# A change to a kernel

A Trainium2 kernel in raw Bass. Each change is traced through the code before it is run; then its result is given, and at the end why.

## The inputs

The reference program's inputs, by name, type and shape:

~~~text
x: float32 [8, 100, 256]
ctx_512: float32 [8, 361, 128]
L0_attn_Wk: float32 [256, 256]
L0_attn_bk: float32 [256]
L0_attn_Wv: float32 [256, 1024]
L0_attn_bv: float32 [1024]
L0_attn_Wf: float32 [1024, 256]
L0_attn_bf: float32 [256]
L0_xattn_Wq: float32 [256, 256]
L0_xattn_bq: float32 [256]
L0_xattn_Wk: float32 [128, 256]
L0_xattn_bk: float32 [256]
L0_xattn_Wv: float32 [128, 256]
L0_xattn_bv: float32 [256]
L0_ffn_W_shared: float32 [256, 256]
L0_ffn_b_shared: float32 [256]
L0_ffn_W_experts: float32 [8, 256, 256]
L0_ffn_b_experts: float32 [8, 256]
L0_ffn_W_router: float32 [8, 256]
L0_ffn_b_router: float32 [8]
L1_attn_w_qkv: float32 [768, 256]
L1_attn_w_proj: float32 [256, 256]
L1_attn_b_proj: float32 [256]
L1_xattn_Wq: float32 [256, 256]
L1_xattn_bq: float32 [256]
L1_xattn_Wk: float32 [128, 256]
L1_xattn_bk: float32 [256]
L1_xattn_Wv: float32 [128, 256]
L1_xattn_bv: float32 [256]
L1_xattn_Wo: float32 [256, 256]
L1_xattn_bo: float32 [256]
L1_ffn_centroids: float32 [8, 256]
L1_ffn_routing_bias: float32 [8]
L1_ffn_Wfc_r: float32 [8, 1024, 256]
L1_ffn_Wproj_r: float32 [8, 256, 1024]
L1_ffn_Wfc_sh: float32 [2, 1024, 256]
L1_ffn_Wproj_sh: float32 [2, 256, 1024]
L2_attn_w_qkv: float32 [256, 768]
L2_attn_b_qkv: float32 [768]
L2_attn_w_proj: float32 [256, 256]
L2_attn_b_proj: float32 [256]
L2_xattn_Wq: float32 [256, 1024]
L2_xattn_Wk: float32 [128, 1024]
L2_xattn_Wv: float32 [128, 1024]
L2_xattn_Wo: float32 [1024, 256]
L2_xattn_bo: float32 [256]
L2_ffn_w1_w: float32 [1024, 256]
L2_ffn_w1_s: float32 [1024]
L2_ffn_w2_w: float32 [1024, 256]
L2_ffn_w2_s: float32 [1024]
L2_ffn_h1_w: float32 [1024, 1024]
L2_ffn_h1_s: float32 [1024]
L2_ffn_h2_w: float32 [1024, 1024]
L2_ffn_h2_s: float32 [1024]
L2_ffn_w3_w: float32 [256, 1024]
L2_ffn_w3_s: float32 [256]
L3_attn_Wq: float32 [256, 256]
L3_attn_Wk: float32 [256, 64]
L3_attn_Wv: float32 [256, 64]
L3_attn_Wo: float32 [256, 256]
L3_xattn_Wq: float32 [256, 256]
L3_xattn_Wkv: float32 [512, 128]
L3_xattn_Wo: float32 [256, 256]
L3_ffn_gru_w_ih: float32 [3072, 256]
L3_ffn_gru_w_hh: float32 [3072, 1024]
L3_ffn_expr_w: float32 [1024, 256]
L3_ffn_ctx_w: float32 [1024, 256]
L3_ffn_ctx_b: float32 [1024]
L3_ffn_gate_w: float32 [8, 512, 256]
L3_ffn_up_w: float32 [8, 512, 256]
L3_ffn_down_w: float32 [8, 256, 512]
L3_ffn_shared_gate_w: float32 [512, 256]
L3_ffn_shared_up_w: float32 [512, 256]
L3_ffn_shared_down_w: float32 [256, 512]
~~~

## The kernel

This version passes the check below. Parts that the changes do not touch are left out, as marked.

~~~python
from contextlib import ExitStack, contextmanager
import numpy as np
import concourse.bass as bass
from concourse import mybir
F32 = mybir.dt.float32
I32 = mybir.dt.int32
ACT = mybir.ActivationFunctionType
ALU = mybir.AluOpType
AX = mybir.AxisListType.X
B, S, D, E = 8, 100, 256, 8
T = B * S
P = 128
C = D // P
NK, KR, KC = 361, 121, 3
NKP = KR * KC
CTX = 128
H = 16
HD = D // H
# ... lines 19 to 22 left out
HALF = T // 2
# ... lines 24 to 38 left out
WA, WA_N = packing(
# ... lines 40 to 45 left out
WB, WB_N = packing(
# ... lines 47 to 49 left out
WC, WC_N = packing(
# ... lines 51 to 55 left out
AT_WORK = 21500
# ... lines 57 to 65 left out
KINDS = dict(A=("first", "whole", "mixture", "turned", "cross"), B=("causal", "wide"), C=("band", "cross"))
# ... lines 67 to 72 left out
WB_USED = WB["r_bv"][0]
SMALL_LOADS = 10
PAIR_TILES = (T * 2 + E * (P - 1)) // P
TWO_HALVES = [(0, 0), (1, 0), (0, 1), (1, 1)] + [(f, half) for f in range(2, 8) for half in range(2)]
class Count:
    def __init__(self, eng, sems):
        self.eng, self.sems = eng, sems
        self.before, self.now = dict(d_evac=2, a_evac=2), {}
        self.lap, self.per, self.parity = None, {}, {"d": 0, "a": 0}
    def add(self, key, n=1):
        self.now[key] = self.now.get(key, 0) + n
        return self.now[key]
    def got(self, key):
        return self.now.get(key, 0)
    def value(self, key, n):
        value = self.before.get(key, 0) + n
# ... lines 89 to 92 left out
    def wait(self, key, n):
        self.eng.wait_ge(self.sems[key], self.value(key, n))
# ... lines 95 to 109 left out
def build(nc, dram, out):
    with ExitStack() as ctx:
        def sb(name, shape):
            return ctx.enter_context(nc.sbuf_tensor(name, shape, F32))
# ... lines 114 to 117 left out
        XNT = sb("XNT", [P, C, T])
        const = sb("const_sb", [P, CONST_N])
        arena = sb("arena", [P, ARENA])
# ... lines 121 to 124 left out
        small = sb("small", [S, 16, B, E])
        cent = sb("cent", [P, C * E])
# ... lines 127 to 130 left out
        rbias = sb("rbias", [S, E])
        banks = ctx.enter_context(nc.psum_tensor("banks", [P, 8, 512], F32))
        turned = scratch("turned", (B, D * S))
# ... lines 134 to 152 left out
        h0T = arena[:, AT_WORK:AT_WORK + 6400].rearrange("p (f t) -> p f t", f=8)
# ... lines 154 to 164 left out
        def block_of(at_, *dims):
            n_ = int(np.prod(dims))
            names_ = "abc"[:len(dims)]
            a = arena[:, at_:at_ + n_]
            return a if len(dims) == 1 else a.rearrange("p (%s) -> p %s" % (" ".join(names_), " ".join(names_)), **dict(zip(names_[:-1], dims)))
# ... lines 170 to 172 left out
        up_w = [block_of(a_, 2, 1024) for a_ in up_at[0]]
# ... lines 174 to 176 left out
        down_w = [block_of(a_, 8, D) for a_ in down_at[0]]
# ... lines 178 to 272 left out
        def room(n, start=None):
            nonlocal at
            if start is not None:
                at = start
            a = arena[:, at:at + n]
            at += n
            return a
# ... lines 280 to 289 left out
        mem = dict(A=common(WA_USED))
        here = mem["A"]
        here["ctx"] = room(B * NKP).rearrange("p (b k) -> p b k", b=B)
        here["vX"] = room(2 * KC * 512).rearrange("p (u c n) -> p u c n", u=2, c=KC)
        shared_at = at
        here["kS"] = room(4 * T).rearrange("p (c t) -> p c t", c=4)
        here["vA"] = room(2 * 1024).rearrange("p (u n) -> p u n", u=2)
# ... lines 297 to 303 stand in the diff
        gT = room(2 * S).rearrange("p (g s) -> p g s", g=2)
        f_b4 = room(D)
# ... lines 306 to 316 stand in the diff
        here["ctx"] = room(B * NKP, WB_USED).rearrange("p (b k) -> p b k", b=B)
        vbv = room(D)
        xbo_row = room(D)[0:1]
# ... lines 320 to 359 left out
        sem = {name: ctx.enter_context(nc.semaphore(name)) for name in names}
        block = ctx.enter_context(nc.Block())
        RING = {"d": 4, "a": 6}
        MARK = {}
# ... lines 364 to 370 left out
        def before(table, ph, i, own=0):
# ... lines 372 to 382 left out
        def columns_of(b, n=1):
            return slice(b * S, (b + n) * S)
# ... lines 385 to 388 left out
        def out_lag(kind):
            return 0 if kind == "mixture" else 2 if kind in ("turned", "first") else 1
        def unit_of(key):
            e, k = UNIT[key]
            return banks[:, 6 + e, :], "m_full%d" % e, "m_evac%d" % e, k
        def stored(i):
            return 16 * (i // 2 + 1)
        def drain_units(i, r):
# ... lines 397 to 402 stand in the diff
        def strip(j):
            return slice(32 * j, 32 * j + 32)
# ... lines 405 to 413 left out
        def _(pe):
            n = Count(pe, sem)
            def open_unit(ring):
                n.wait(ring + "_evac", n.got(ring + "_evac") - 1)
                bank = RING[ring] + n.parity[ring]
                n.parity[ring] ^= 1
                return banks[:, bank, :], n.add(ring + "_evac")
            def evacuated(ring, unit=None):
                n.wait(ring + "_evac", n.got(ring + "_evac") if unit is None else unit)
            def full(ring, last):
                last.then_inc(sem[ring + "_full"], 1)
                n.add(ring + "_full")
# ... lines 426 to 431 left out
            def tokens(ring, parts, cols, bias=None):
                u, k = open_unit(ring)
                for i, (a, b) in enumerate(parts):
                    last = nc.tensor.matmul(u[0:S, 0:cols], a, b, start=i == 0, stop=bias is None and i == len(parts) - 1)
                if bias is not None:
                    last = nc.tensor.matmul(u[0:S, 0:cols], ones[0:1, 0:S], bias, start=False, stop=True)
                full(ring, last)
                return k
            passed = {}
            def wait(name, value):
                if passed.get(name, 0) < value:
                    pe.wait_ge(sem[name], value)
                    passed[name] = value
            opened, ring, held = [0, 0], [1], []
            def open_m(*key):
                assert key not in UNIT, key
                e = 1 - held[0] if held else 1 - ring[0]
                ring[0] = e
                if opened[e]:
                    wait("m_evac%d" % e, opened[e])
                opened[e] += 1
                UNIT[key] = e, opened[e]
                return banks[:, 6 + e, :], "m_full%d" % e
            def need(*key):
                _, _, evac, value = unit_of(key)
                wait(evac, value)
# ... lines 458 to 471 left out
            def group_work(ph, i, r):
# ... lines 473 to 528 left out
                if (i, r) == next_at(ph):
                    turn_group(ph, len(KINDS[ph]), 0)
            def drain_unit(m):
                i, q = m // 6, m % 6
                u, full_ = open_m("C", "xw", i, q)
# ... lines 534 to 539 stand in the diff
                nc.tensor.matmul(u[:, 0:NK], w[:, c * P:(c + 1) * P], mem[ph]["ctx"][:, i % B, 0:NK], start=True, stop=True
                                 ).then_inc(sem[full_], 1)
            def values_of(ph, i, half):
                if kind_of(ph, i) == "whole":
                    w, keys = wa("x_wv").rearrange("p (h e) -> p h e", h=H), [slice(*e) for e in EXACT]
                else:
                    w = (wa("y_wv") if ph == "A" else wc("x_wv")).rearrange("p (h e) -> p h e", h=H)[:, :, 0:HD]
# ... lines 547 to 649 left out
                            last = nc.tensor.matmul(banks[0:S, 4 + jj, columns_of(c)], k_, q_, start=True, stop=True, skip_group_check=True)
                last.then_inc(sem["t_full"], 1)
# ... lines 652 to 657 stand in the diff
                for k in range(4):
                    for e in range(2):
# ... lines 660 to 663 left out
                u, full_ = open_m(ph, "sum", i, half)
# ... lines 665 to 709 left out
            def out_product(ph, i):
# ... lines 711 to 724 left out
                elif kind == "first":
                    wait("gelu", 2 * b + 2)
# ... lines 727 to 790 left out
                    nc.tensor.matmul(w[0:EXACT[c][1] - EXACT[c][0], :], mem[ph]["ctx"][:, j % B, slice(*EXACT[c])],
                                     wb("x_wv")[:, 512 * half:512 * half + 512], start=True, stop=True).then_inc(sem[full_], 1)
# ... lines 793 to 811 left out
            def stream(ph):
                for i in range(-3, items_of(ph) + 2):
                    if i == (-1 if ph == "C" else -3):
                        wait("set_done", 1 + "ABC".index(ph))
                    now, then = kind_of(ph, i), kind_of(ph, i + 1)
                    past, later = kind_of(ph, i - 1), kind_of(ph, i + 2)
                    if ph == "A" and later == "whole":
                        wait("l_wa", 32)
                        wait("l_ctxs", 16)
# ... lines 821 to 825 left out
                    for r in range(4):
# ... lines 827 to 845 left out
                        if units[:1] == [0]:
                            wait("l_gru", 16)
                            need(ph, "xT", len(KINDS[ph]), 0, 1)
                        if now == "cross":
# ... lines 850 to 855 stand in the diff
                            keys_of(ph, i + 2, r - 1)
                        if now == "cross":
# ... lines 858 to 892 left out
            def turn_rest(ph):
                wait("ln", norms_before(ph, len(KINDS[ph]), 1) + 1)
# ... lines 895 to 897 left out
            def all_features(ring, parts, half):
                u, k = open_unit(ring)
                for i, (w, x) in enumerate(parts):
                    last = nc.tensor.matmul(u[:, 0:HALF], w, x[:, half * HALF:(half + 1) * HALF],
                                            start=i == 0, stop=i == len(parts) - 1)
                full(ring, last)
                return k
# ... lines 905 to 917 stand in the diff
                return n.value("a_full", k)
            def sort_pairs(stage):
                pe.wait_ge(sem["picked"], stage + 1)
                u, _ = open_unit("d")
# ... lines 922 to 928 left out
            def turn_pairs(stage, t):
# ... lines 930 to 933 left out
                if t >= 2:
                    pe.wait_ge(sem["xt_evac"], stage * PAIR_TILES + t - 1)
# ... lines 936 to 939 left out
            def pairs_ready(stage, t):
                pe.wait_ge(sem["xt_evac"], stage * PAIR_TILES + t + 1)
# ... lines 942 to 954 left out
            def pairs_down(t, k):
                evacuated("a", k)
                pe.wait_ge(sem["l_down%d" % (t % 3)], load_of(0, t))
                u, k = open_unit("d")
                for f in range(8):
                    last = nc.tensor.matmul(u[:, 0:D], pair_h[:, t % 2, f, :], down_w[t % 3][:, f, :], start=f == 0, stop=f == 7)
                full("d", last)
# ... lines 962 to 978 stand in the diff
            RING["a"] = 2
            for t in range(PAIR_TILES + 1):
                if t + 1 < PAIR_TILES:
                    turn_pairs(0, t + 1)
                if t < PAIR_TILES:
# ... lines 984 to 987 left out
            pe.wait_ge(sem["l_up%d" % shared_slot], load_of(0, PAIR_TILES))
            features(up_w[shared_slot], range(16))
            evacuated("a")
# ... lines 991 to 996 stand in the diff
                if q == 2:
                    turn_rest("B")
                all_features("a", [(w1[:, kk, f * P:(f + 1) * P], XNT[:, kk, :]) for kk in range(C)], half)
                all_features("d", [(w2[:, kk, f * P:(f + 1) * P], XNT[:, kk, :]) for kk in range(C)], half)
            evacuated("d")
            MARK["slots"] = []
# ... lines 1003 to 1014 left out
            pe.wait_ge(sem["l_ctxs"], 48)
# ... lines 1016 to 1018 left out
            def token_products(i, w, units):
                rows = min(P, T - i * P)
                for q in range(units):
                    ring = "ad"[q % 2]
# ... lines 1023 to 1060 left out
            def step_of(i, turned):
                pe.wait_ge(sem["h_turned"], turned + 1)
                gates(i, 0, (0, 1, 2, 3), opens=True)
                gates(i, 1, (0, 1), opens=True)
                pe.wait_ge(sem["h_turned"], turned + 2)
# ... lines 1066 to 1131 left out
        def _(act):
# ... lines 1133 to 1139 left out
            def evac(dst, rows, cols, func=ACT.Copy, scale=1.0):
                nc.scalar.activation(dst, like(dst, take()[0:rows, 0:cols]), func, scale=scale).then_inc(sem["a_evac"], 1)
            def taken(*key):
                u, full_, evac_, value = unit_of(key)
                act.wait_ge(sem[full_], value)
                return u, evac_
            def evacuate(dst, rows, cols, *key, func=ACT.Copy, bias=0.0, scale=1.0):
                u, evac_ = taken(*key)
                nc.scalar.activation(dst, u[0:rows, 0:cols], func, bias=bias, scale=scale).then_inc(sem[evac_], 1)
            def group_work(ph, i, r):
                qA = mem[ph].get("qA")
                for s, kind in enumerate(KINDS[ph]):
                    for g in range(2):
# ... lines 1153 to 1157 left out
                        if kind == "band" and (at_, r) == (0, 3):
                            u, evac_ = taken(ph, s, g, "v")
# ... lines 1160 to 1199 left out
                if (i, r) == next_at(ph):
                    for kk in range(C):
                        u, evac_ = taken(ph, "xT", len(KINDS[ph]), 0, kk)
# ... lines 1203 to 1214 left out
            def values_of(ph, i, half):
                lo, hi, rows = ((0, 2, 120), (2, 3, KR))[half]
                u, evac_ = taken(ph, "vX", i, half)
# ... lines 1218 to 1268 left out
            def stream(ph):
                nc.scalar.preload_act_table(ACT.Exp)
                for i in range(-3, items_of(ph) + 2):
                    if i == (-1 if ph == "C" else -3):
                        act.wait_ge(sem["set_done"], 1 + "ABC".index(ph))
                    now, then = kind_of(ph, i), kind_of(ph, i + 1)
# ... lines 1275 to 1279 left out
                    for r in range(4):
# ... lines 1281 to 1292 left out
                        if now == "cross":
                            exponentials(ph, i, 2 * r + 1)
# ... lines 1295 to 1300 stand in the diff
                            nc.scalar.activation(XNT[:, :, columns_of(b)], u[:, 0:2 * S].rearrange("p (c q) -> p c q", c=C), ACT.Copy
                                                 ).then_inc(sem[evac_], 1)
                        if kind_of(ph, i - 2) == "turned" and r == 1:
                            u, evac_ = taken(ph, "oR", i - 2)
                            b = (i - 2) % B
                            nc.scalar.activation(XNT[:, :, columns_of(b)], u[:, 0:2 * S].rearrange("p (c q) -> p c q", c=C), ACT.Copy
                                                 ).then_inc(sem[evac_], 1)
# ... lines 1308 to 1310 left out
                        if past == "first" and r in (1, 2):
                            half = r - 1
                            act.wait_ge(sem["divided"], 2 * (i - 1) + half + 1)
                            for c in range(4 * half, 4 * half + 4):
# ... lines 1315 to 1321 stand in the diff
                            wide_step(ph, i, r, 1)
            evacuate(causalT[:, :], S, S, "A", "causalT")
            stream("A")
            def turned_rest():
                for b in range(4, B):
                    evac(XNT[:, :, b * S:(b + 1) * S], P, 2 * S)
# ... lines 1328 to 1339 stand in the diff
            RING["a"] = 2
            for t in range(PAIR_TILES):
                for half in range(2):
                    evac(pair_h[:, t % 2, 4 * half:4 * half + 4, :].rearrange("p f t -> p (f t)"), P, 512, ACT.Gelu)
            RING["a"] = 6
            features(range(16))
# ... lines 1346 to 1349 left out
            for q, (f, half) in enumerate(TWO_HALVES):
# ... lines 1351 to 1355 left out
                nc.scalar.activation(silu2[:, q % 2, :], u[:, 0:HALF], ACT.Silu, scale=s2[:, 0, f:f + 1]
                                     ).then_inc(sem["a_evac"], 1)
            for i in range(16):
                dst = h1T if i < 8 else h0T
                for half in range(2):
                    u = take()
                    nc.scalar.activation(dst[:, i % 8, half * HALF:(half + 1) * HALF], u[:, 0:HALF], ACT.Gelu,
                                         scale=s2[:, 2 + i // 8, i % 8:i % 8 + 1]).then_inc(sem["a_evac"], 1)
# ... lines 1364 to 1385 left out
            def gated_features(i):
# ... lines 1387 to 1389 left out
                nc.scalar.activation(silu3[:, i % 2, :], u[:, 0:HALF], ACT.Silu).then_inc(sem["a_evac"], 1)
            for i in range(8):
                gated_features(i)
            for t in range(PAIR_TILES):
# ... lines 1394 to 1397 left out
                if t == 14:
                    n.wait("gate_d", n.add("gate_d"))
                    nc.scalar.activation(small[:, 12, :, 0], small[:, 11, :, 0], ACT.Exp).then_inc(sem["gate_e"], 1)
                    n.add("gate_e")
        @block.vector
        def _(dve):
            n = Count(dve, sem)
            steps = [0]
            def step(ins):
                steps[0] += 1
                ins.then_inc(sem["v_step"], 1)
                dve.wait_ge(sem["v_step"], steps[0])
# ... lines 1410 to 1430 left out
            def emptied(last):
                last.then_inc(sem["d_evac"], 1)
            def own():
                n.wait("d_evac", n.got("d_evac"))
            def kernel_rows(u, chunks, width=S):
                return u[:, 0:chunks * width].rearrange("p (k s) -> p k s", k=chunks)
            def evac(dst, rows, cols):
                emptied(nc.vector.tensor_copy(dst, like(dst, take()[0:rows, 0:cols])))
# ... lines 1439 to 1484 left out
            def taken(*key):
                u, full_, evac_, value = unit_of(key)
                dve.wait_ge(sem[full_], value)
                return u, evac_
            def emptied_now(last, *key):
                _, _, evac_, value = unit_of(key)
# ... lines 1491 to 1503 left out
            def rotated(dst, key, scale, shift):
                rotations[0] += 1
                turn_c, turn_s = turn[:, rotations[0] % 2, 0:4 * S], turn[:, rotations[0] % 2, 4 * S:]
                for part, (name, t) in enumerate((("cos", turn_c), ("sin", turn_s))):
                    u, _ = taken(*key, part)
# ... lines 1509 to 1512 left out
            def group_work(ph, i, r):
                for s, kind in enumerate(KINDS[ph]):
                    for g in range(2):
# ... lines 1516 to 1520 left out
                        if kind == "mixture" and (at_, r) == (0, 3):
                            u, _ = taken(ph, s, g, "router")
# ... lines 1523 to 1549 left out
            def lower(ph, i):
                u, evac_ = taken(ph, "top", i)
# ... lines 1552 to 1565 left out
            def divided_half(ph, i, half):
                u, evac_ = taken(ph, "sum", i, half)
                inverse = one_over(ph, u, 0)
                signal(evac_)
                u, evac_ = taken(ph, "pv", i, half)
# ... lines 1571 to 1573 left out
            def divided(ph, i):
                kind, oT = kind_of(ph, i), mem[ph]["oT"]
                if kind == "whole":
                    u, _ = taken(ph, "pv", i)
# ... lines 1578 to 1581 left out
                elif kind != "turned":
                    u, evac_ = taken(ph, "pv", i)
                    inverse = one_over(ph, u, 16)
                    nc.vector.tensor_tensor(oT[:, 0:4 * S], u[:, 0:4 * S], inverse, ALU.mult).then_inc(sem[evac_], 1)
            def add_out(ph, i):
                u, _ = taken(ph, "out", i)
# ... lines 1588 to 1591 left out
            def drain_unit(m):
                i, q = m // 6, m % 6
                u, evac_ = taken("C", "xw", i, q)
                nc.vector.tensor_copy(xw_out[:, i % 2, 512 * q:512 * q + 512], u[:, :]).then_inc(sem[evac_], 1)
            def values_of(ph, i, half):
                whole = kind_of(ph, i) == "whole"
                u, evac_ = taken(ph, "vX", i, half)
# ... lines 1599 to 1605 left out
            def expert_pair(ph, i, j):
                b = i % B
                xs = X[:, b * D:(b + 1) * D]
                u, _ = taken(ph, "expert", i, j)
# ... lines 1610 to 1622 left out
            def own_values(ph, i):
                u, evac_ = taken(ph, "v", i, 0)
                dst = mem[ph]["vC"][0:S, i % 2, :].rearrange("p (h e) -> p h e", h=H)[:, :, 0:HD]
                nc.vector.tensor_tensor(dst, u[0:S, 0:D].rearrange("p (h e) -> p h e", h=H), vbv[0:S].rearrange("p (h e) -> p h e", h=H),
                                        ALU.add).then_inc(sem[evac_], 1)
            def first_values(ph, i, half):
                u, evac_ = taken(ph, "v", i, half)
                nc.vector.tensor_copy(mem[ph]["vA"][0:S, i % 2, 512 * half:512 * half + 512], u[0:S, 0:512]).then_inc(sem[evac_], 1)
            def wide_step(ph, i, r, e):
# ... lines 1632 to 1652 left out
                if 0 <= p + 8 < 8 * B and v_ < 6:
                    c, half = v_ // 2, v_ % 2
                    u_, evac_ = taken(ph, "vW", j, v_)
                    rows = EXACT[c][1] - EXACT[c][0]
                    nc.vector.tensor_copy(vW[0:rows, j % 2, c, 512 * half:512 * half + 512], u_[0:rows, :]).then_inc(sem[evac_], 1)
            def stream(ph):
                for i in range(-3, items_of(ph) + 2):
                    if i == (-1 if ph == "C" else -3):
                        dve.wait_ge(sem["set_done"], 1 + "ABC".index(ph))
                    now, then, past = kind_of(ph, i), kind_of(ph, i + 1), kind_of(ph, i - 1)
# ... lines 1663 to 1665 left out
                    for r in range(4):
# ... lines 1667 to 1698 left out
                        if past == "cross" and r == 1 or past in ("band", "causal", "wide") and r == 2:
                            add_out(ph, i - 1)
# ... lines 1701 to 1706 stand in the diff
                            add_out(ph, i - 2)
                            norm_after(ph, i - 2)
# ... lines 1709 to 1716 stand in the diff
                            wide_step(ph, i, r, 0)
                            wide_step(ph, i, r, 1)
            nc.vector.memset(stats[:, :, :], 0.0).then_inc(sem["d_evac"], 2)
            nc.vector.memset(small[:, :, :, :], 0.0).then_inc(sem["a_evac"], 2)
# ... lines 1721 to 1764 left out
            def pairs_chosen():
                nc.vector.tensor_tensor(chosen[:, 0:B], small[:, 8], small[:, 9], ALU.add).then_inc(sem["picked"], 1)
# ... lines 1767 to 1789 left out
            def shared_rows(then=None, batches=range(B)):
                for b in batches:
                    xs = X[:, b * D:(b + 1) * D]
                    emptied(nc.vector.tensor_tensor(xs, xs, take()[0:S, 0:D], ALU.add))
                    if then is not None:
                        own()
                        then(b)
                own()
            def pair_tiles(stage, between=lambda t: None):
                def turned(t):
                    dve.wait_ge(sem["xt_full"], stage * PAIR_TILES + t + 1)
# ... lines 1801 to 1817 left out
            def pairs_back(stage, then=lambda g: None):
                for g in range(4):
                    dve.wait_ge(sem["l_%s%d" % (("back", "fin")[stage], g)], 64 - 32 * stage)
                    for k in range(2):
                        for b in range(2 * g, 2 * g + 2):
                            xs = X[:, b * D:(b + 1) * D]
                            last = nc.vector.scalar_tensor_tensor(xs, pair_back[:, b, k, :], small[:, 5 + 2 * k, b, 0:1], xs, ALU.mult, ALU.add)
                        step(last)
                    then(g)
            phase_over()
# ... lines 1828 to 1838 stand in the diff
            pick_two(B, small[:, 0], small[:, 1])
# ... lines 1840 to 1850 stand in the diff
            phase_over()
            norm_rest("B")
            n.add("a_evac", -4)
            dve.wait_ge(sem["l_scales"], 16)
            for q, (f, half) in enumerate(TWO_HALVES):
# ... lines 1856 to 1873 left out
            n.wait("a_evac", n.got("a_evac"))
# ... lines 1875 to 2148 left out
        def _(pool):
            steps = [0]
            def step(ins):
                steps[0] += 1
                ins.then_inc(sem["g_step"], 1)
                pool.wait_ge(sem["g_step"], steps[0])
# ... lines 2155 to 2211 left out
            pool.wait_ge(sem["phase"], 1)
# ... lines 2213 to 2219 left out
            pool.wait_ge(sem["l_wb"], 16 * 4)
# ... lines 2221 to 2245 left out
            for t in range(PAIR_TILES):
                pool.wait_ge(sem["y_ready"], PAIR_TILES + t + 1)
# ... lines 2248 to 2252 left out
        def _(sp):
# ... lines 2254 to 2267 left out
            def row_of(name):
                at_, n_ = WA[name]
# ... lines 2270 to 2275 left out
            sp.dma_start(xbv, row_of("r_x_bv").rearrange("o n -> (o n)").partition_broadcast(P)).then_inc(sem["l_small"], 16)
            sp.dma_start(rtb, row_of("r_router").rearrange("o n -> (o n)").partition_broadcast(P)).then_inc(sem["l_small"], 16)
            sp.dma_start(ybv.rearrange("p (h e) -> p h e", h=H),
                         row_of("r_y_bv").rearrange("o (h e) -> (o h) e", h=H)[:, 0:HD].partition_broadcast(P)).then_inc(sem["l_small"], 16)
            sp.dma_start(abv, row_of("r_a_bv").rearrange("o (c p) -> p (o c)", p=P), allow_slow_non_contiguous=True).then_inc(sem["l_small"], 16)
            ctx_rows = dram["ctxT"].rearrange("(b p) k -> p b k", b=B)
            sp.dma_start(mem["A"]["ctx"], ctx_rows).then_inc(sem["l_ctxs"], 16)
# ... lines 2283 to 2286 left out
            sp.dma_start(cent[:, :], dram["centroids"]).then_inc(sem["l_rb"], 16)
            sp.dma_start(rbias[:, :], dram["routing_bias"].partition_broadcast(S)).then_inc(sem["l_rb"], 16)
            turned_rows = turned.rearrange("b (c p s) -> b p c s", c=C, p=P)
            turned_back = turned.rearrange("b (s d) -> b s d", s=S)
            for b in range(B):
                _, _, evac_, value = unit_of(("A", "pv", 3 * B + b))
                sp.wait_ge(sem[evac_], value)
                sp.dma_start(turned_rows[b], XNT[:, :, columns_of(b)]).then_inc(sem["o_turn"], 16)
                sp.wait_ge(sem["o_turn"], 16 * b + 16)
                if b >= 2:
                    _, full_, _, value = unit_of(("A", "oR", 3 * B + b - 2))
                    sp.wait_ge(sem[full_], value)
                sp.dma_start(XN[:, b * D:(b + 1) * D], turned_back[b]).then_inc(sem["turn%d" % (b % 2)], 16)
            fcs = dram["fc"].rearrange("(e p) n -> e p n", e=E1)
# ... lines 2301 to 2319 stand in the diff
            def load_up(stage, t):
                if t == 1 and stage == 0:
                    sp.wait_ge(sem["a_full"], MARK["shared1_up"])
                if t == shared_slot and stage == 1:
                    sp.wait_ge(sem["d_full"], MARK["shared3_up"])
                if t >= 3:
                    sp.wait_ge(sem["da"[stage == 0] + "_full"], MARK["up%d" % stage][t - 3])
                experts = (fcs, gus)[stage]
                sp.dma_start(words(up_at[stage][t % 3], 2048), experts[bass.ds(expert_of(stage, t), 1)].rearrange("o p n -> (o p) n")
                             if t < PAIR_TILES else experts[E + 1]).then_inc(sem["l_up%d" % (t % 3)], 16)
            def load_down(stage, t):
                if t == 1 and stage == 0:
                    sp.wait_ge(sem["d_full"], MARK["shared1_down"])
                if t >= 3:
                    sp.wait_ge(sem["d_full"], MARK["down%d" % stage][t - 3])
                experts, n_ = ((pjs, 2048), (dns, 1024))[stage]
                sp.dma_start(words(down_at[stage][t % 3], n_), experts[bass.ds(expert_of(stage, t), 1)].rearrange("o p n -> (o p) n")
                             if t < PAIR_TILES else experts[E + 1]).then_inc(sem["l_down%d" % (t % 3)], 16)
            def load_rows(stage, t):
                if t >= 3:
                    sp.wait_ge(sem["xt_full"], stage * PAIR_TILES + t - 2)
                sp.dma_start(pair_x[:, t % 3], pair_rows[t * P:t * P + P]).then_inc(sem["l_px%d" % (t % 3)], 16)
            def store_rows(stage, t):
                sp.wait_ge(sem["y_ready"], stage * PAIR_TILES + t + 1)
# ... lines 2344 to 2361 stand in the diff
            region_tiles = region_rows.rearrange("(t p) w -> t p w", p=P)
            def load_sorted(t):
                if t >= 5:
                    sp.wait_ge(sem["xt_full"], PAIR_TILES + t - 4)
# ... lines 2366 to 2368 left out
            def region_transfers():
# ... lines 2370 to 2388 left out
                for i in range(2):
                    sp.wait_ge(sem["l_pv%d" % i], rows_of(0, PAIR_TILES - 2 + i, 2))
                for g in range(4):
                    for k in range(2):
                        rows = pair_vals[1 + k * T:1 + (k + 1) * T].rearrange("(s b) d -> s b d", b=B)
                        sp.dma_start(pair_back[:, 2 * g:2 * g + 2, k], rows[:, 2 * g:2 * g + 2]).then_inc(sem["l_fin%d" % g], 16)
# ... lines 2395 to 2400 stand in the diff
            blank_at = WA["r_a_bv"][0]
            blank = dram["WA"][1:113, blank_at:blank_at + 8 * (D + 1)]
            sp.dma_start(region_rows.rearrange("(e q r) w -> q e (r w)", q=112, r=8), blank.unsqueeze(1).to_broadcast([112, E, 8 * (D + 1)])
                         ).then_inc(sem["l_fill"], 16)
            sp.wait_ge(sem["phase"], 3)
            load(arena[:, 6400:6432], "s2", "l_scales")
            load(arena[:, 4096:6144], "w3", "l_w3")
            sp.dma_start(w3s[0:S, :], dram["w3s"].partition_broadcast(S)).then_inc(sem["l_w3"], 16)
            def load_last_pair():
                load(arena[:, AT_WC:AT_WC + WC_N], "WC", "l_wc")
                sp.dma_start(mem["C"]["ctx"], ctx_rows).then_inc(sem["l_ctxs"], 16)
# ... lines 2412 to 2418 left out
                at_wo, _ = WC["wo"]
# ... lines 2420 to 2423 left out
            for i in range(16):
                if i >= 4:
                    sp.wait_ge(sem["a_evac"], MARK["slots"][i - 4])
# ... lines 2427 to 2442 left out
            for key in (("C", 0, 1, "q", 3, 1), ("C", 1, 1, "q", 3)):
                _, full_, _, value = unit_of(key)
                sp.wait_ge(sem[full_], value)
            load(cw.rearrange("p k g -> p (k g)"), "ctx_w", "l_cw")
            load_whh([(j, early_whh // 4, early_whh % 4) for j in range(4)])
            def store_drained(i):
                for q in (4, 5):
                    _, _, evac_, value = unit_of(("C", "xw", i, q))
                    sp.wait_ge(sem[evac_], value)
# ... lines 2452 to 2454 left out
            sp.wait_ge(sem["phase"], 4)
# ... lines 2456 to 2477 left out
                sp.wait_ge(sem["a_evac"], MARK["xw"]["a_evac"] + units)
# ... lines 2479 to 2539 left out
                sp.wait_ge(sem["phase"], 5 + g)
# ... lines 2541 to 2578 left out
def layouts(a):
# ... lines 2580 to 2597 left out
    wb = dict(
# ... lines 2599 to 2601 left out
        r_bv=pad_heads(bb[None, 2 * D:])[0], r_bo=a["L2_attn_b_proj"], r_x_bo=z("bo"))
# ... lines 2603 to 2622 left out
    return dict(
        const=pack(CONST, CONST_N, constants()), x=a["x"], ctxT=context.reshape(B * CTX, NKP),
        WA=pack(WA, WA_N, wa), WB=pack(WB, WB_N, wb), WC=pack(WC, WC_N, wc),
# ... lines 2626 to 2634 left out
def kernel(**inputs):
# ... lines 2636 to 2639 left out
    dram = {name: nc.dram_tensor(name, m.shape, F32, kind="ExternalInput").ap() for name, m in arrays.items()}
# ... lines 2641 to 2643 left out
~~~

## The check

Each version is built for the chip and then run in the instruction-level simulator with its race detector on. The run must end, and the outputs must be finite and agree with the reference within bounds. A version can fail by a data race, a semaphore race, a deadlock, NaN or inf, wrong values, a read of memory that it has not written, or a refusal by the build. The simulator fills memory that was never written with NaN and refuses most reads of bytes that still belong to an earlier tile. The race detector takes semaphore waits and drains, with what follows from them, as order. Queue order serves between TensorE's matmuls and transposes, except in the row-tile case below; on another engine it does not order a compute instruction's write after an earlier compute instruction's read, whatever the distance. It also counts as data races, when nothing orders them, two engines on one PSUM bank and 32-partition quadrant, reads included; two matmuls from different row tiles of one tiling mode into one bank and quadrant; and two Pool instructions in which different Q7 cores both read or both write the same 16 partitions, the cores being counted from each operand's start partition. A wait on an engine's compute instruction covers its earlier compute instructions. Most reads of SBUF or PSUM bytes last written under another tensor's name are refused, padding included.

## Change 1, to the kernel above

~~~diff
--- before.py
+++ after.py
@@ -297,7 +297,10 @@
         shared_end = at
         here["kX"] = room(3 * 4 * NK, shared_at).rearrange("p (u c k) -> p u c k", u=3, c=4)
         assert at <= shared_end
-        k1 = room(2 * C * NK, shared_end).rearrange("p (u c k) -> p u c k", u=2, c=C)
+        ybv = room(D, shared_end)
+        yq = room(4)
+        yk = room(4)
+        k1 = room(2 * C * NK).rearrange("p (u c k) -> p u c k", u=2, c=C)
         v1 = room(2 * KC * D).rearrange("p (u c n) -> p u c n", u=2, c=KC)
         P1 = here["pT"][0:S, 4000:4000 + 2 * NKP].rearrange("p (u k) -> p u k", u=2)
         gates4 = room(2 * P)[0:S].rearrange("p (g b e) -> p g b e", g=2, b=4)
@@ -306,11 +309,8 @@
         bf_row = room(D)[0:1]
         bo_row = room(D)[0:1]
         xbv = room(D)
-        ybv = room(D)
         rtb = room(E)
         abv = room(8)
-        yq = room(4)
-        yk = room(4)
         ak = room(4)
         assert at <= ARENA, at
         mem["B"] = here = {}
@@ -397,6 +397,9 @@
             return {(15, r): range(2 * r, 2 * r + 2), (16, 0): range(8, 11), (16, 1): range(11, 14), (16, 2): range(14, 16), (16, 3): range(16, 18)
                     }.get((i, r), ())
         DRAINED = 3
+        early_h = block_of(WB_USED, 8, HALF)
+        def early_units(i, r):
+            return {(38, 1): (0,), (38, 3): (1,), (39, 0): (2,), (39, 1): (3,), (39, 2): (4,), (39, 3): (5,), (40, 0): (6, 7)}.get((i, r), ())
         def key_chunk(c):
             return slice(120 * c, 120 * c + KR)
         EXACT = ((0, 121), (121, 241), (241, 361))
@@ -534,6 +537,14 @@
                 for kk in range(C):
                     last = nc.tensor.matmul(u[:, :], XNT[:, kk, i * P:i * P + P], wih_flat[:, kk, 512 * q:512 * q + 512], start=kk == 0, stop=kk == C - 1)
                 last.then_inc(sem[full_], 1)
+            def early_unit(m):
+                if m == 0:
+                    wait("l_shared", 16)
+                    need("A", "xT", len(KINDS["A"]), 0, 1)
+                u, full_ = open_m("A", "shared", m)
+                for kk in range(C):
+                    last = nc.tensor.matmul(u[:, 0:HALF], up_w[1][:, kk, m * P:m * P + P], XNT[:, kk, 0:HALF], start=kk == 0, stop=kk == C - 1)
+                last.then_inc(sem[full_], 1)
             def keys_of(ph, i, c):
                 w = wa("x_wk") if kind_of(ph, i) == "whole" else wa("y_wk") if ph == "A" else wc("x_wk")
                 u, full_ = open_m(ph, "kX", i, c)
@@ -652,6 +663,7 @@
             def weighted_half(ph, i, half):
                 m = mem[ph]
                 wait("t_free", before(TILES_OF, ph, i + 1))
+                need(ph, "v", i, 0)
                 need(ph, "v", i, 1)
                 by_head = m["pT"][0:S, i % 2 * H * S:(i % 2 + 1) * H * S].rearrange("p (j c q) -> p j c q", j=4, c=4)
                 u, full_ = open_m(ph, "pv", i, half)
@@ -850,6 +862,8 @@
                             key_rows(ph, i, 2 * r)
                             if units:
                                 drain_unit(units.pop(0))
+                        for m in early_units(i, r) if ph == "A" else ():
+                            early_unit(m)
                         if later == "cross":
                             keys_of(ph, i + 2, r)
                         if later == "whole" and r in (1, 2):
@@ -905,13 +919,14 @@
             def down(hid, w, chunks, of=columns_of):
                 for b in range(B):
                     tokens("d", [(hid[:, f, of(b)], w[:, f, :]) for f in range(chunks)], D)
-            def router_rows(w):
-                u, _ = open_unit("d")
-                for b in range(B):
+            def router_rows(ring, batches):
+                w = cent[:, :].rearrange("p (k e) -> p k e", k=C)
+                u, _ = open_unit(ring)
+                for n_, b in enumerate(batches):
                     for kk in range(C):
-                        last = nc.tensor.matmul(u[0:S, b * E:(b + 1) * E], XNT[:, kk, b * S:(b + 1) * S], w[:, kk, :],
+                        last = nc.tensor.matmul(u[0:S, n_ * E:(n_ + 1) * E], XNT[:, kk, columns_of(b)], w[:, kk, :],
                                                 start=kk == 0, stop=kk == C - 1)
-                full("d", last)
+                full(ring, last)
             def features(w, units):
                 for i in units:
                     k = all_features("a", [(w[:, kk, i // 2 * P:i // 2 * P + P], XNT[:, kk, :]) for kk in range(C)], i % 2)
@@ -962,17 +977,22 @@
                 MARK["down0"].append(n.value("d_full", k))
             for name in ("up0", "down0", "up1", "down1"):
                 MARK[name] = []
-            pe.wait_ge(sem["l_shared"], 16)
-            features(up_w[1], range(0, 8, 2))
+            def shared_row(b):
+                hid = early_h if b < 4 else h0T
+                tokens("d", [(hid[:, f, columns_of(b)], down_w[1][:, f, :]) for f in range(8)], D)
+            pe.wait_ge(sem["l_rb"], 32)
+            router_rows("a", range(4))
+            pe.wait_ge(sem["l_shared"], 32)
+            pe.wait_ge(sem["gelu"], 2 * B + 1)
+            shared_row(0)
             turn_rest("A")
-            pe.wait_ge(sem["l_rb"], 32)
-            router_rows(cent[:, :].rearrange("p (k e) -> p k e", k=C))
+            router_rows("d", range(4, B))
             features(up_w[1], range(1, 8, 2))
             sort_pairs(0)
-            MARK["shared1_up"] = features(up_w[1], range(8, 16))
+            MARK["shared1_up"] = features(up_w[1], range(9, 16, 2))
             evacuated("a")
-            pe.wait_ge(sem["l_shared"], 32)
-            down(h0T, down_w[1], 8)
+            for b in range(1, B):
+                shared_row(b)
             MARK["shared1_down"] = n.value("d_full", n.got("d_evac"))
             turn_pairs(0, 0)
             ups = []
@@ -991,6 +1011,7 @@
             pe.wait_ge(sem["l_down%d" % shared_slot], load_of(0, PAIR_TILES))
             down(h0T, down_w[shared_slot], 8)
             pe.wait_ge(sem["l_wb"], 16 * 4)
+            pe.wait_ge(sem["l_ctxs"], 32)
             stream("B")
             pe.wait_ge(sem["l_w2"], 32)
             for q, (f, half) in enumerate(TWO_HALVES):
@@ -1295,6 +1316,15 @@
                         for m in drain_units(i, r) if ph == "C" else ():
                             if m >= 11:
                                 drain_unit(m)
+                        if ph == "A" and (i, r) == (40, 0):
+                            for m in early_units(i, r):
+                                evacuate(early_h[:, m, :], P, HALF, "A", "shared", m, func=ACT.Gelu)
+                            for m in (4, 5):
+                                _, _, evac_, value = unit_of(("A", "shared", m))
+                                act.wait_ge(sem[evac_], value)
+                            for m in range(6):
+                                last = nc.scalar.activation(early_h[:, m, :], early_h[:, m, :], ACT.Gelu)
+                            last.then_inc(sem["gelu"], 1)
                         if past == "turned" and r == 0:
                             u, evac_ = taken(ph, "pv", i - 1)
                             b = (i - 1) % B
@@ -1315,7 +1345,7 @@
                                 o_ = mem[ph]["oT"][:, columns_of(c)]
                                 last = nc.scalar.activation(o_, o_, ACT.Gelu, bias=abv[:, c:c + 1])
                             last.then_inc(sem["gelu"], 1)
-                        if then == "turned" and r == 2:
+                        if then in ("first", "turned") and r == 2:
                             own_values(ph, i + 1, 0)
                         if ph == "B":
                             wide_step(ph, i, r, 0)
@@ -1328,12 +1358,11 @@
             def features(units):
                 for i in units:
                     evac(h0T[:, i // 2, i % 2 * HALF:i % 2 * HALF + HALF], P, HALF, ACT.Gelu)
-            features(range(0, 8, 2))
+            evac(small[:, 14, 0:4], S, 4 * E)
             turned_rest()
             act.wait_ge(sem["raw"], 1)
             nc.scalar.activation(small[:, 0:2], small[:, 14:16], ACT.Sigmoid).then_inc(sem["raw"], 1)
-            features(range(1, 8, 2))
-            features(range(8, 16))
+            features(range(1, 16, 2))
             n.wait("gate_d", n.add("gate_d"))
             nc.scalar.activation(small[:, 12, :, 0], small[:, 11, :, 0], ACT.Exp).then_inc(sem["gate_e"], 1)
             n.add("gate_e")
@@ -1701,6 +1730,9 @@
                             norm_after(ph, i - 1)
                         for m in units:
                             drain_unit(m)
+                        for m in early_units(i, r) if ph == "A" and i < 40 else ():
+                            u, evac_ = taken("A", "shared", m)
+                            nc.vector.tensor_copy(early_h[:, m, :], u[:, 0:HALF]).then_inc(sem[evac_], 1)
                         if (then == "whole" or then == "cross" and ph == "A") and r in (1, 2):
                             values_of(ph, i + 1, r - 1)
                         if kind_of(ph, i - 2) == "turned" and r == 2:
@@ -1709,8 +1741,8 @@
                         group_work(ph, i, r)
                         if then == "causal" and r == 2:
                             own_values(ph, i + 1)
-                        if then == "first" and r >= 2:
-                            first_values(ph, i + 1, r - 2)
+                        if then == "first" and r == 3:
+                            first_values(ph, i + 1, 1)
                         if r == 3 and then in ("first", "band", "cross", "causal"):
                             lower(ph, i + 1)
                         if ph == "B":
@@ -1828,11 +1860,14 @@
             norm_rest("A")
             step(nc.vector.tensor_tensor(X[:, :], X[:, :], XN[:, :], ALU.add))
             sort_tables()
+            shared_rows(batches=range(1))
             dve.wait_ge(sem["l_rb"], 32)
             u = take()
-            raw = u[0:S, 0:B * E].rearrange("p (b e) -> p b e", b=B)
-            step(nc.vector.tensor_copy(small[:, 14], raw))
-            emptied(nc.vector.tensor_tensor(small[:, 15], raw, rbias[:, :].unsqueeze(1).to_broadcast([S, B, E]), ALU.add))
+            emptied(nc.vector.tensor_copy(small[:, 14, 4:B], u[0:S, 0:4 * E].rearrange("p (b e) -> p b e", b=4)))
+            own()
+            n.add("a_evac", 1)
+            n.wait("a_evac", n.got("a_evac"))
+            step(nc.vector.tensor_tensor(small[:, 15], small[:, 14], rbias[:, :].unsqueeze(1).to_broadcast([S, B, E]), ALU.add))
             n.wait("d_evac", n.got("d_evac"))
             signal("raw")
             dve.wait_ge(sem["raw"], 2)
@@ -1840,11 +1875,11 @@
             pairs_chosen()
             pairs_placed()
             shares(B)
-            shared_rows()
+            shared_rows(batches=range(1, B))
             pair_tiles(0)
             pairs_back(0)
             shared_rows(statistics)
-            n.add("a_evac", 32 + 2 * PAIR_TILES)
+            n.add("a_evac", 24 + 2 * PAIR_TILES)
             phase_over()
             dve.wait_ge(sem["l_wb"], 16 * 4)
             stream("B")
@@ -2301,19 +2336,17 @@
             pjs = dram["pj"].rearrange("(e p) n -> e p n", e=E1)
             words = lambda at_, n_: arena[:, at_:at_ + n_]
             sp.dma_start(words(up_at[0][1], 2048), fcs[E]).then_inc(sem["l_shared"], 16)
-            sp.wait_ge(sem["phase"], 1)
+            _, _, evac_, value = unit_of(("A", "out", 4 * B - 1))
+            sp.wait_ge(sem[evac_], value)
             sp.wait_ge(sem["l_shared"], 16)
             sp.dma_start(words(down_at[0][1], 2048), pjs[E]).then_inc(sem["l_shared"], 16)
+            sp.wait_ge(sem["phase"], 1)
             sp.wait_ge(sem["zero_set"], 1)
             sp.dma_start(pair_rows.rearrange("(t p) d -> p t d", p=P), pair_y[:, 0].unsqueeze(1).to_broadcast([P, PAIR_TILES, D])
                          ).then_inc(sem["l_zero"], 16)
             sp.dma_start(arena[:, 0:WB_USED], dram["WB"][:, 0:WB_USED]).then_inc(sem["l_wb"], 16)
             bias_of = lambda name: dram["WB"][0:1, WB[name][0]:WB[name][0] + WB[name][1]]
-            sp.dma_start(vbv.rearrange("p (h e) -> p h e", h=H),
-                         bias_of("r_bv").rearrange("o (h e) -> (o h) e", h=H)[:, 0:HD].partition_broadcast(P)).then_inc(sem["l_wb"], 16)
-            sp.dma_start(xbo_row, bias_of("r_x_bo")).then_inc(sem["l_wb"], 16)
-            sp.dma_start(mem["B"]["ctx"], ctx_rows).then_inc(sem["l_ctxs"], 16)
-            sp.wait_ge(sem["l_wb"], 48)
+            sp.wait_ge(sem["l_wb"], 16)
             sp.dma_start(arena[16:17, WB["wo"][0]:WB["wo"][0] + D], bias_of("r_bo")).then_inc(sem["l_wb"], 16)
             def expert_of(stage, t):
                 return sp.value_load((tiles_i, expert_il)[stage][0:1, t:t + 1], min_val=0, max_val=E - 1)
@@ -2344,18 +2377,20 @@
                 sp.dma_start(pair_outs[t * P:t * P + P], pair_y[:, t % 2]).then_inc(sem["l_py%d" % (t % 2)], 16)
             def tile_transfers(stage, last):
                 sp.wait_ge(sem["tiles_known"], stage + 1)
-                for t in range(2):
+                for t in (0, 2):
                     load_up(stage, t)
                     load_down(stage, t)
+                load_up(stage, 1)
                 sp.wait_ge(sem["l_sorted"], 16 * 16 * (stage + 1))
                 for t in range(3):
                     load_rows(stage, t)
+                load_down(stage, 1)
                 for t in range(PAIR_TILES + 2):
-                    if t + 2 <= last:
+                    if 3 <= t + 2 <= last:
                         load_up(stage, t + 2)
                     if t + 3 < PAIR_TILES:
                         load_rows(stage, t + 3)
-                    if t + 2 <= last:
+                    if 3 <= t + 2 <= last:
                         load_down(stage, t + 2)
                     if t >= 2:
                         store_rows(stage, t - 2)
@@ -2395,6 +2430,10 @@
             gus = dram["gu"].rearrange("(e p) n -> e p n", e=E3)
             dns = dram["dn"].rearrange("(e p) n -> e p n", e=E3)
             tile_transfers(0, PAIR_TILES)
+            sp.dma_start(vbv.rearrange("p (h e) -> p h e", h=H),
+                         bias_of("r_bv").rearrange("o (h e) -> (o h) e", h=H)[:, 0:HD].partition_broadcast(P)).then_inc(sem["l_wb"], 16)
+            sp.dma_start(xbo_row, bias_of("r_x_bo")).then_inc(sem["l_wb"], 16)
+            sp.dma_start(mem["B"]["ctx"], ctx_rows).then_inc(sem["l_ctxs"], 16)
             sp.wait_ge(sem["phase"], 2)
             load(arena[:, AT_W12:AT_W12 + 2048], "w1", "l_w2")
             load(arena[:, AT_W12 + 2048:AT_W12 + 4096], "w2", "l_w2")
~~~

### Trace

1. The hunks in order.
- (a) `ybv`, `yq`, `yk` (264 words) move from the arena tail to `shared_end`; `k1` follows them.
- (b) New `early_h` = 8 x 400 words at `WB_USED`, plus the table `early_units`.
- (c) PE `early_unit` on the m banks 6/7, key ("A","shared",m).
- (d) `weighted_half` gains `need(ph, "v", i, 0)`.
- (e) `early_unit` is called in `stream("A")`.
- (f) `router_rows` takes a ring and batches.
- (g) The PE sequence after stream A: router on "a", `shared_row`, odd features.
- (h) PE waits `l_ctxs` 32 before stream B.
- (i) ACT at (40,0) evacuates units 6, 7, applies Gelu to 0..5 and increments `gelu`.
- (j) `own_values(ph, i+1, 0)` on ACT now also for "first"; DVE keeps half 1.
- (k) ACT: router evacuation into `small[:, 14, 0:4]`, features odd only.
- (l) DVE evacuates early units 0..5.
- (m) DVE router, `shared_rows` split, `a_evac` count 32 -> 24.
- (n) SP: earlier `down_at[0][1]` load; `vbv`, `xbo_row`, B `ctx` loads move after `tile_transfers(0, ...)`; slot order 0, 2, 1.

2. (a) Space: 256+4+4 words leave one place and enter another, so `assert at <= ARENA` sees the same total. The SP loads go by name. Could `up_at[0][1]`, loaded while cross still runs, cover the new `ybv`? Its address is left out, so no printed line shows an overlap or excludes one. The same holds for `down_at[0][1]` over the tail. The move itself takes the three y biases out of the tail and leaves `xbv`, `rtb`, `abv`, `ak` and the biases of earlier kinds there.

3. (b) What lives at `WB_USED`..+3200? In phase B: `ctx` (8*363 = 2904), then `vbv` and `xbo_row` (256 each), 3416 in all. Previously these were loaded before the pair tiles and stayed live through them, so pair buffers and slots cannot lie there. The WB load covers `arena[:, 0:WB_USED]`, just below. In phase A this range is inside whatever WA places there; the packing is left out.

4. (c, e) Items of A: first 0-7, whole 8-15, mixture 16-23, turned 24-31, cross 32-39; the loop runs i = -3..41, so (38,1) to (40,0) all occur. Unit 0 waits `l_shared` 16 and the key ("A","xT",5,0,1). The right operand is `XNT[:, kk, 0:HALF]`, batches 0..3, exactly group 0. `turned_rest` later writes only b = 4..7. If `next_at("A")` came after (38,1), `UNIT` would lack the key and the trace would raise an error; `next_at` is left out. Batch 3's last cross item is 35, added at (36,1), so two items remain for the norm and turn. The output is 400 fp32 columns, within one bank.

5. (l, i) Do both sides take every unit once? (38,1), (38,3), (39,0..3) give units 0..5 to DVE (`i < 40`), and (40,0) gives 6, 7 to ACT. Each increments its own `m_evac`, and `open_m` waits for it before reuse. ACT then waits the evac values of units 4 and 5. Unit 5's wait is on a DVE instruction and covers DVE's earlier copies, so the in-place Gelu of 0..5 reads finished data. The last Gelu takes `gelu` from 16 to 17 (two per first item, eight items), and it covers the ACT writes of 6 and 7. PE waits `2 * B + 1` = 17. Closed.

6. (d, j) Does the split of first values lose an order? Previously half 1 on DVE covered half 0. Now ACT writes half 0, and the added `need(ph, "v", i, 0)` supplies that wait. The body of ACT's `own_values` is left out; it already has a `half` argument for "turned", and its destination for "first" cannot be read.
Could ACT block? At r = 2 it first waits `divided` for half 1 of i-1, then takes v half 0. If PE opened v before sum and pv of that half, one of them would need v's bank and ACT would sit behind `divided`. If DVE's `divided_half` comes at or before its old r = 2 `first_values`, PE must already issue pv first, or the former DVE order would have stuck. DVE's call place is left out; the paired indices 1, 2 agree with that order.

7. (g, k) Ring "a" after stream A. PE: router 1, `turn_rest` 4, features 1,3,5,7 (4), features 9,11,13,15 (4) = 13. ACT: `small` 1, `turned_rest` 4, `range(1, 16, 2)` 8 = 13, in the same order. Formerly 4+4+4+8 = 20. DVE's count falls from 32 to 1+24 = 25, also by 7. Closed.
The first DVE wait on `a_evac` asks for at least one counted unit. The router is the first unit, so a count that already holds the turned four only waits longer; PE and ACT reach those without anything DVE does later.

8. Ring "d": PE issues `shared_row(0)`, router for 4..7, `sort_pairs`, `shared_row` 1..7. DVE takes `shared_rows(range(1))`, router, the sort, then `range(1, B)`. They match. `X += XN` precedes as a `step`. Could banks 4/5 still be read by ACT's exponentials when `shared_row(0)` writes? The `gelu` 17 increment follows item 39's exponentials on ACT and covers them. Router "a" uses banks 6/7 at the place where features used them first before; the stream's closing lines are left out.

9. Router values: ACT writes `small[:, 14, 0:4]`, DVE writes `4:B`, disjoint. DVE does `own()` and the `a_evac` wait before `small[:, 15]` reads all of 14 with `rbias`, which is covered by `l_rb` 32. `raw` then releases the Sigmoid. PE reaches router "d" without needing `raw`, so no cycle arises.

10. Hidden rows: `hid = early_h if b < 4 else h0T`. Columns for b = 3 end at 400, inside HALF. For b = 4..7, `h0T` holds half 1, from odd units at `i // 2`. `evacuated("a")` precedes rows 1..7, and the `gelu` wait precedes row 0. Closed.

11. (n) Slot order, PAIR_TILES = 2616 // 128 = 20, slots t % 3. Slot 2 now loads before the shared expert's marks. Does it hit `h0T`? `down(h0T, down_w[shared_slot], 8)` uses slot 20 % 3 = 2 together with `h0T`, so they are disjoint; step 3 excludes `early_h`. `load_up(0,1)` still waits `shared1_up`, and `load_down(0,1)` waits `shared1_down`. The loop condition `3 <= t + 2` skips only slot 2, already done. `load_rows` 0..2 now precede the `shared1_down` wait; where `pair_x` lies is left out.

12. Late B loads. `l_wb`: WB 16, SP waits 16, `r_bo` 32, later `vbv` and `xbo_row` to 64; every printed consumer waits 64. By then SP has passed `shared1_down`, so row 3's reads of `early_h` precede the overwrite. `ctx` raises `l_ctxs` to 32, which PE now waits; C waits 48.
Is there a cycle? Pool waits `l_wb` 64 after its phase-1 lines. `tile_transfers(0)` waits `l_sorted`, which must then come before that Pool wait. The seven lines in between are left out. Gathers back after the Pool wait would not block SP, since they follow the stores.

13. `l_shared`: SP waits 16 before issuing the second load, so no later increment can meet an earlier wait. The Trainium skill's DMA page says only the full 16 means that all data landed, and each wait here is a full multiple. The "out" evac of item 31 transitively orders the readers of earlier kinds before the down load.

14. Weighing: counts, ring order, new waits and overwrites close on printed lines. The riskiest new access is `early_h`, written by two engines, read by PE and overwritten by B's `ctx`; the `gelu` 17 wait and `shared1_down` close it. What remains is unseen: addresses (WA at `WB_USED`, the slot-1 regions), Pool's lines before its `l_wb` wait, and ACT's `own_values`. No printed line leads to a failure, so the forecast is a pass.

Verdict before the run: it passes the check (chance of passing: 72 in 100).

### Result

The version passed the check. It also gave the right result on a Trainium2 chip.

## Why change 1 passed

A near version failed with a data race:

~~~text
RaceCondition: Single-core race (core 0)
READ(arena) without proper synchronization with prior op WRITE(arena) that updates l_ctxs to 32, but this READ only waited on l_ctxs >= 16. The prior op is SDMA packets on HWDGE queue of SP (qSPDynamicHW) engines 0,1,2,3,4,5,6,7,8,9,10,11,12,13,14,15 (#127 on engine 0).
Prior Instruction I-20482 :  SP DMACopy out=[dt.float32@arena_set+10248:[[43400, 128], [363, 8], [1, 363]]] in=[dt.float32@ctxT_set:[[363, 128], [46464, 8], [1, 363]]] queue=qSPDynamicHW mode=Copy oob_is_err=True cce_op=AluOpType.bypass single_packet=False ant_dge_precooked=True  update:S[l_ctxs]+=16
[cut]
~~~

From that version to this one:

~~~diff
--- before.py
+++ after.py
@@ -1012,4 +1012,5 @@
             down(h0T, down_w[shared_slot], 8)
             pe.wait_ge(sem["l_wb"], 16 * 4)
+            pe.wait_ge(sem["l_ctxs"], 32)
             stream("B")
             pe.wait_ge(sem["l_w2"], 32)
~~~

The place most easily broken is the move of `sp.dma_start(mem["B"]["ctx"], ctx_rows)` behind `tile_transfers(0, PAIR_TILES)`. Before the change it stood ahead of the `r_bo` load, whose increment takes `l_wb` to 64. Now both late `l_wb` loads, `vbv` and `xbo_row`, precede it, so PE's `pe.wait_ge(sem["l_wb"], 16 * 4)` can pass while `ctx` is still landing. The added `pe.wait_ge(sem["l_ctxs"], 32)` before `stream("B")` orders PE's reads of `mem[ph]["ctx"]` behind it.

The near version lacks only that line. Its message names the write, I-20482, the copy from `ctxT` that takes `l_ctxs` to 32, and a read that waited only for 16, the value of the phase A load. The reader is not named; a PE matmul on `ctx` is likely.

The rule comes from the message, and the Trainium skill's DMA page agrees: only the full completion count says that the data landed, and one DMA's semaphore does not in general vouch for another's. In the earlier kernel the protection was likely a later load on the same queue; no message confirms that.

`early_h`, overwritten by the same load and, past its 2904 words, by the `vbv` and `xbo_row` loads, is kept by SP's wait on `MARK["shared1_down"]`.

The trace in hindsight. The forecast was right. Step 12 decided it: "`ctx` raises `l_ctxs` to 32, which PE now waits" is the line that the near version lacks. Step 14 ranks `early_h` as riskiest; its closing lines hold, but the near run broke at `ctx`.



Recounted: 2904 + 512 = 3416 words, ring "a" 20 to 13, DVE 32 to 25, `gelu` 17, PAIR_TILES 20.

Steps 2, 3, 4, 6, 8, 11 and 12 left points on omitted lines: slot addresses, what WA holds at `WB_USED`, `next_at`, ACT's `own_values`, the end of the stream, `pair_x`, and Pool's lines before its `l_wb` wait. The pass settles these for the simulator, with no overlap or cycle met; the chip run gave the right result.

To carry over. When a DMA load is moved behind the loads whose semaphore its reader waits on, check that the reader waits for that load's own semaphore at the new full count, not at the value left by an earlier load.
